# A change to a kernel

A Trainium2 kernel in raw Bass. Each change is traced through the code before it is run; then its result is given, and at the end why.

## The inputs

From the reference program:

~~~python
kernel_name = 'mk_lm_tower_d1_tok_ids1024_r4_835627'
~~~

The reference program's inputs, by name, type and shape:

~~~text
x: int32 [4, 512]
L0_tok_weight: float32 [256, 50257]
L0_tok_bias: float32 [256]
L0_attn_Wq: float32 [256, 128]
L0_attn_Wk: float32 [256, 128]
L0_attn_Wv: float32 [256, 256]
L0_attn_Wgk1: float32 [256, 16]
L0_attn_Wgk2: float32 [16, 128]
L0_attn_bgk2: float32 [128]
L0_attn_Wg: float32 [256, 256]
L0_attn_gnw: float32 [16]
L0_attn_Wo: float32 [256, 256]
L0_ffn_wq: float32 [256, 256]
L0_ffn_wk: float32 [256, 256]
L0_ffn_wv: float32 [256, 256]
L0_ffn_wo: float32 [256, 256]
L0_ffn_w_router: float32 [256, 8]
L0_ffn_wg: float32 [8, 256, 704]
L0_ffn_wu: float32 [8, 256, 704]
L0_ffn_wd: float32 [8, 704, 256]
L0_ffn_g1: float32 [256]
L0_ffn_g2: float32 [256]
~~~

## The kernel

This version passes the check below. Parts that the changes do not touch are left out, as marked.

~~~python
from contextlib import ExitStack
import numpy as np
import concourse.bass as bass
from concourse import mybir
ALU = mybir.AluOpType
ACT = mybir.ActivationFunctionType
AX = mybir.AxisListType
F32 = mybir.dt.float32
F16 = mybir.dt.float16
I32 = mybir.dt.int32
P = 128
B, T, D = 4, 512, 256
KC = D // P
TT = T // P
NT = B * TT
H = 16
DK, DV = 8, 16
HPG, G = 4, 4
LOW = 16
SUB = 64
HD = 16
VW = H * (HD + 1) + 32 - (HD + 1)
ST = 64
X, HID, TOP = 8, 704, 2
HC = [(c * P, min(P, HID - c * P)) for c in range(-(-HID // P))]
XT = (NT * P * TOP + X * (P - 1)) // P
ROWS = XT * P
# ... lines 28 to 30 left out
def shape_constants():
    i = np.arange(P)
    inv = 1.0 / 10000.0 ** (np.arange(0, HD, 2, dtype=np.float32) / HD)
    ang = np.einsum("i,j->ij", np.arange(T, dtype=np.float32), inv)
    cos = np.cos(np.concatenate([ang, ang], -1)).astype(np.float32)
    sin = np.sin(np.concatenate([ang, ang], -1)).astype(np.float32)
    sin[:, :HD // 2] *= -1
    tile = lambda a: np.ascontiguousarray(a.reshape(TT, P, HD).transpose(1, 0, 2).reshape(P, -1))
    gate = np.ones(T, np.float32)
    gate[::SUB] = 0
    rows = H * DK
    e_reset = np.ones((X, NT), np.float32)
    e_reset[:, 0] = 0
    f = lambda a: np.ascontiguousarray(a, np.float32)
    parts = [
        ("ident", f(np.eye(P))),
        ("upto", f(i[:, None] <= i[None, :])),
        ("before", f(i[:, None] < i[None, :])),
        ("ones", f(np.ones((P, P)))),
        ("cos", tile(cos)), ("sin", tile(sin)),
        ("powers", f(np.broadcast_to(np.float32(-0.5), (P, TT * H)))),
# ... lines 52 to 62 stand in the diff
        ("ident16", np.eye(P)),
        ("future_k", np.where(i[None, :] > i[:, None], NEVER, 0)),
        ("future_q", np.where(i[:, None] > i[None, :], NEVER, 0)),
    ]
    return packed(parts), packed(first), packed([(n, a.astype(np.float16)) for n, a in half])
def packed(parts):
# ... lines 69 to 72 left out
    return np.ascontiguousarray(np.concatenate([a for _, a in parts], 1)), where
UNROLL = True
CONST, CONST_FIRST, CONST_HALF = shape_constants()
class Arena:
    def __init__(self, tensor, words):
        self.tensor, self.words, self.at = tensor, words, 0
    def take(self, *shape, dtype=F32):
        n = int(np.prod(shape))
        words = n if dtype != F16 else n // 2
        assert self.at + words <= self.words, (self.at, words, self.words)
        ap = self.tensor[:, self.at:self.at + words]
        self.at += words
        if dtype != F32:
            ap = ap.bitcast(dtype)
        if len(shape) > 1:
            names = "abcd"[:len(shape)]
            ap = ap.rearrange(f"p ({' '.join(names)}) -> p {' '.join(names)}",
                              **{k: v for k, v in zip(names, shape)})
        return ap
def spread(ap, axis, n):
    ap = ap.unsqueeze(axis)
    shape = list(ap.shape)
    shape[axis] = n
    return ap.broadcast_to(shape)
def nds(t):
    return bass.ds(t, 1)
def repeat(eng, n, body):
    if UNROLL:
        for i in range(n):
            body(i)
    else:
        with eng.Fori(0, n) as i:
            body(i)
class Order:
    def __init__(self, eng, sem, base=0):
        self.eng, self.sem, self.base, self.n = eng, sem, base, 0
    def after(self, ins):
        self.n += 1
        ins.then_inc(self.sem, 1)
        self.eng.wait_ge(self.sem, self.base + self.n)
def linear_attention(nc, ctx, s):
    ar = Arena(s.scratch, s.scratch_words)
    xn = ar.take(TT, D)
    xT = ar.take(KC, T)
    z1T = ar.take(T)
    zb = ar.take(T)
    e1 = ar.take(T)
    ls = ar.take(T)
    e_in = ar.take(T)
    e_inv = ar.take(T)
    e_out = ar.take(T)
    qd = ar.take(TT, P)
    qi = ar.take(TT, P)
    qx = ar.take(HPG, TT, P)
    ka = ar.take(TT, P)
# ... lines 128 to 151 stand in the diff
    def _(eng):
        eng.wait_ge(s.ids_in, 16)
        for t in range(NT):
            nc.gpsimd.indirect_dma_start(
                out=s.h[:, t, :], out_offset=None, in_=s.table,
                in_offset=bass.IndirectOffsetOnAxis(ap=s.ids[:, t:t + 1], axis=0),
# ... lines 158 to 247 stand in the diff
                        m = eng.matmul(
                            ps[:, g, :].rearrange("p (j n) -> p j n", j=HPG)[:, :, i * SUB:(i + 1) * SUB],
                            k[32 * g:32 * g + 32, t, :], qx[32 * g:32 * g + 32, :, t, i * SUB:(i + 1) * SUB],
                            start=True, stop=True)
# ... lines 252 to 321 stand in the diff
            eng.tensor_tensor_scan(ls, c("subreset"), zb, 0.0, ALU.mult, ALU.add).then_inc(sem["ls"], 1)
            eng.wait_ge(sem["ls"], b + 1)
            ls_s = ls.rearrange("p (a n) -> p a n", n=SUB)
            eng.tensor_tensor(e_out.rearrange("p (a n) -> p a n", n=SUB),
# ... lines 326 to 332 stand in the diff
            kp = ps[:, 3, :].rearrange("p (t n) -> p t n", n=P)
            lo, hi = slice(0, SUB), slice(SUB, P)
# ... lines 335 to 385 stand in the diff
    n1 = ar.take(TT, D)
    n1T = ar.take(KC, T)
    qk = ar.take(2 * D)
    rot = ar.take(2 * D)
    sq = ar.take(TT, H, ST, dtype=F16)
    sk = ar.take(TT, H, ST, dtype=F16)
    qT = ar.take(H // 2, T, dtype=F16)
    kT = ar.take(H // 2, T, dtype=F16)
# ... lines 394 to 397 left out
    stats, mv, rn = ar.take(TT, 6), ar.take(TT, 2), ar.take(2, TT)
    ssq, r2 = ar.take(TT), ar.take(TT)
    oT = n1T
# ... lines 401 to 404 left out
    PER = 2 * X * KC // B
    heads = n1
    ps, c = s.psum, s.const
    at = {0: 0, 1: 4, 3: 7, 2: 8}
    block_of = lambda kt, qt: at[kt] + qt - kt
    names = ["mv", "rn", "n1", "n1Tp", "n1T", "qkp", "vp", "va", "rope", "hi", "stk", "sTp", "qT", "kT", "mp", "mx",
             "neg", "s2Tp", "q2T", "pp", "exp", "pv", "on", "oTp", "oT", "yp", "g", "ssq", "r2", "n2", "nTp",
             "nT", "lp", "lg", "qkr", "oq", "oqTp", "split", "w0", "w1", "dve", "act", "pool"]
    sem = {n: ctx.enter_context(nc.semaphore("att_" + n)) for n in names}
    block = ctx.enter_context(nc.Block())
    @block.gpsimd
    def _(eng):
        o = Order(eng, sem["pool"])
        def sequence(b):
            eng.wait_ge(sem["mv"], b + 1)
            eng.tensor_scalar(rn[:, 0, :], mv[:, :, 1], 1e-5, None, ALU.add).then_inc(sem["pool"], 1)
            eng.tensor_scalar(rn[:, 1, :], mv[:, :, 1], 1.0 + 1e-6, 1e-11, ALU.mult, ALU.add).then_inc(sem["pool"], 1)
            o.n += 2
            eng.wait_ge(sem["pool"], o.base + o.n)
            rf = rn.rearrange("p a t -> p (a t)")
            eng.tensor_tensor(rf, rf, c("powers")[:, 0:2 * TT], ALU.pow).then_inc(sem["rn"], 1)
            for n in range(PER):
                eng.wait_ge(sem[f"w{n % 2}"], 16 * (b * (PER // 2) + n // 2 + 1))
                w, w16, xk = stage[:, n % 2, :], (s.wg, s.wu)[n % 2], b * (PER // 2) + n // 2
                part = lambda i: w16[:, bass.ds(xk, 1), i, :].rearrange("p a n -> p (a n)")
                o.after(eng.tensor_scalar(w, w, W_SCALE, None, ALU.mult))
                o.after(eng.tensor_copy(part(0), w))
                eng.tensor_tensor(part(1), w, part(0), ALU.subtract).then_inc(sem["split"], 1)
            eng.wait_ge(sem["ssq"], (b + 1) * TT)
            o.after(eng.tensor_scalar(r2, ssq, 1.0 / D, 1e-6, ALU.mult, ALU.add))
            eng.tensor_tensor(r2, r2, c("powers")[:, 0:TT], ALU.pow).then_inc(sem["r2"], 1)
        repeat(eng, B, sequence)
    @block.sync
    def _(eng):
        def sequence(b):
            for n in range(PER):
                if b * PER + n >= 2:
                    eng.wait_ge(sem["split"], b * PER + n - 1)
                w, xk = s.wgu_dram[n % 2], b * (PER // 2) + n // 2
                eng.dma_start(stage[:, n % 2, :], w[bass.ds(xk, 1)].rearrange("a p n -> p (a n)"))\
                   .then_inc(sem[f"w{n % 2}"], 16)
        repeat(eng, B, sequence)
    @block.scalar
    def _(eng):
        o = Order(eng, sem["act"])
        def sequence(b):
            for k in range(KC):
                eng.wait_ge(sem["n1Tp"], b * KC + k + 1)
                eng.activation(n1T[:, k, :], ps[:, k, :], ACT.Copy).then_inc(sem["n1T"], 1)
            for t in range(TT):
                eng.wait_ge(sem["vp"], b * TT + t + 1)
                eng.activation(vh[:, t, :, 0:HD], ps[:, 4 + t % 2, 0:D].rearrange("p (h d) -> p h d", h=H),
                               ACT.Copy).then_inc(sem["va"], 1)
                eng.wait_ge(sem["rope"], b * TT + t + 1)
                hv = lambda a: a.rearrange("p (h d) -> p h d", h=H)
                two = lambda a: a.rearrange("p h (j d) -> p h j d", d=HD)
                eng.activation(two(sq[:, t, :, 0:2 * HD]), spread(hv(qk[:, 0:D]), 2, 2), ACT.Copy, scale=HD ** -0.5)\
                   .then_inc(sem["hi"], 1)
                eng.activation(two(sk[:, t, :, 0:3 * HD])[:, :, 0:3:2, :], spread(hv(qk[:, D:2 * D]), 2, 2), ACT.Copy)\
                   .then_inc(sem["hi"], 1)
# ... lines 465 to 473 left out
            for h in range(H):
# ... lines 475 to 477 left out
                src = ps[:, 3 * (h % 2):3 * (h % 2) + 3, :].rearrange("p a n -> p (a n)")[:, 0:10 * P]
                eng.activation(pT[:, h % 2, :], src, ACT.Exp).then_inc(sem["exp"], 1)
            for k in range(KC):
                eng.wait_ge(sem["oTp"], b * KC + k + 1)
                eng.activation(oT[:, k, :], ps[:, k, :], ACT.Copy).then_inc(sem["oT"], 1)
            for t in range(TT):
                eng.wait_ge(sem["g"], b * 2 + t // 2 + 1)
                eng.activation(rot[:, 0:D], x[:, t, :], ACT.Square, accum_out=ssq[:, t:t + 1]).then_inc(sem["ssq"], 1)
                eng.wait_ge(sem["ssq"], b * TT + t + 1)
            for k in range(KC):
                eng.wait_ge(sem["nTp"], b * KC + k + 1)
                eng.activation(nT[:, k, :], ps[:, 4 + k, :], ACT.Copy).then_inc(sem["nT"], 1)
        repeat(eng, B, sequence)
    @block.tensor
    def _(eng):
        eng.wait_ge(s.att_w_in, s.att_w_n)
        def sequence(b):
# ... lines 495 to 501 left out
            def project(t):
                if t >= 2:
                    eng.wait_ge(sem["qkr"], b * TT + t - 1)
                    eng.wait_ge(sem["va"], b * TT + t - 1)
                for k in range(KC):
                    m = eng.matmul(ps[:, 2 + t % 2, :], n1T[:, k, t * P:(t + 1) * P], s.wqkv[:, k, 0:2 * D],
                                   start=k == 0, stop=k == KC - 1)
                m.then_inc(sem["qkp"], 1)
                for k in range(KC):
                    m = eng.matmul(ps[:, 4 + t % 2, 0:D], n1T[:, k, t * P:(t + 1) * P], s.wqkv[:, k, 2 * D:3 * D],
                                   start=k == 0, stop=k == KC - 1)
                m.then_inc(sem["vp"], 1)
# ... lines 514 to 532 left out
            for t in range(TT):
                for a in range(H // 2):
# ... lines 535 to 537 left out
                    for r in range(2):
                        rows = slice(r * ST, (r + 1) * ST)
# ... lines 540 to 555 left out
            def scores(h):
                rows = slice((h % 2) * ST, (h % 2 + 1) * ST)
# ... lines 558 to 595 left out
            eng.wait_ge(sem["oT"], (b + 1) * KC)
            for t in range(TT):
# ... lines 598 to 600 left out
                if t % 2:
                    m.then_inc(sem["yp"], 1)
# ... lines 603 to 619 left out
    def _(eng):
        eng.wait_ge(s.att_w_in, s.att_w_n - 1)
        o = Order(eng, sem["dve"])
# ... lines 623 to 632 left out
        def sequence(b):
            row = lambda t: s.h[:, nds(b * TT + t), :].rearrange("p a d -> p (a d)")
            for t in range(TT):
                eng.bn_stats(stats[:, t, :], row(t)).then_inc(sem["dve"], 1)
            o.n += TT
            eng.wait_ge(sem["dve"], o.base + o.n)
# ... lines 639 to 643 left out
            m.then_inc(sem["mv"], 1)
            eng.wait_ge(sem["mv"], b + 1)
            eng.wait_ge(sem["dve"], o.base + o.n)
# ... lines 647 to 653 left out
            for t in range(TT):
                eng.wait_ge(sem["qkp"], b * TT + t + 1)
                if t:
                    eng.wait_ge(sem["hi"], b * TT * 2 + 2 * t)
                else:
                    eng.wait_ge(sem["hi"], b * TT * 2)
# ... lines 660 to 667 left out
                eng.tensor_tensor(qk, qk, rot, ALU.add).then_inc(sem["rope"], 1)
                eng.wait_ge(sem["rope"], b * TT + t + 1)
                o.after(eng.memset(sq[:, t, :, 3 * HD:3 * HD + 1], 0.0))
                eng.wait_ge(sem["hi"], (b * TT + t) * 2 + 2)
# ... lines 672 to 701 left out
            for i in range(2):
                eng.wait_ge(sem["yp"], b * 2 + i + 1)
                eng.tensor_tensor(x[:, 2 * i:2 * i + 2, :], x[:, 2 * i:2 * i + 2, :],
                                  ps[:, 2 + i, :].rearrange("p (t d) -> p t d", t=2), ALU.add).then_inc(sem["g"], 1)
            hb = s.h[:, bass.ds(b * TT, TT), :]
# ... lines 707 to 714 left out
            eng.tensor_copy(s.logits[:, bass.ds(b * TT, TT), :],
                            ps[:, 6, 0:TT * X].rearrange("p (t e) -> p t e", e=X)).then_inc(sem["lg"], 1)
        repeat(eng, B, sequence)
def routing(nc, ctx, s):
    ar = Arena(s.scratch, s.scratch_words)
    ar.at = s.wd_words
    stage = ar.take(DQ, DC, D)
    tx = lambda: ar.take(NT, X)
    eq, one1, one2, lg2, both, pref, tot = (tx() for _ in range(7))
# ... lines 724 to 727 left out
    cmp_t, own = ar.take(XT, X), ar.take(XT)
    tiles_i = ar.tensor[:, ar.at:ar.at + X].bitcast(I32)
    ps, c = s.psum, s.const
    names = ["both", "cnt", "slots", "e", "we", "dve", "pad", "wd0", "wd1", "wd2", "hi", "lo"]
    sem = {n: ctx.enter_context(nc.semaphore("route_" + n)) for n in names}
    block = ctx.enter_context(nc.Block())
    @block.vector
    def _(eng):
        o = Order(eng, sem["dve"])
# ... lines 737 to 747 left out
        eng.tensor_tensor(both, one1, one2, ALU.add).then_inc(sem["both"], 1)
        eng.tensor_tensor(w2s, m2, m1, ALU.subtract).then_inc(sem["e"], 1)
# ... lines 750 to 774 left out
        for n in range(X * DQ):
            eng.wait_ge(sem["hi"], n + 1)
            eng.scalar_tensor_tensor(s.wd[:, n * DC:(n + 1) * DC, 1, :], stage[:, n % DQ, :, :], W_SCALE,
                                     s.wd[:, n * DC:(n + 1) * DC, 0, :], ALU.mult, ALU.subtract).then_inc(sem["lo"], 1)
    @block.scalar
    def _(eng):
        eng.wait_ge(sem["e"], 1)
        eng.activation(w2s, w2s, ACT.Exp).then_inc(sem["we"], 1)
        for n in range(X * DQ):
            eng.wait_ge(sem[f"wd{n % DQ}"], 16 * DC * (n // DQ + 1))
            eng.activation(s.wd[:, n * DC:(n + 1) * DC, 0, :], stage[:, n % DQ, :, :], ACT.Copy, scale=W_SCALE)\
               .then_inc(sem["hi"], 1)
    @block.tensor
    def _(eng):
        eng.wait_ge(sem["both"], 1)
        rhs = both.rearrange("p t e -> p (t e)")
        eng.matmul(ps[:, 0, 0:NT * X], c("before"), rhs, start=True, stop=True)
        eng.matmul(ps[:, 1, 0:NT * X], c("ones"), rhs, start=True, stop=True).then_inc(sem["cnt"], 1)
    @block.sync
    def _(eng):
        eng.wait_ge(sem["pad"], 1)
        for n in range(X * DQ):
            x, q = divmod(n, DQ)
            if n >= DQ:
                eng.wait_ge(sem["lo"], n - DQ + 1)
# ... lines 800 to 803 left out
    def _(eng):
# ... lines 805 to 812 left out
def experts(nc, ctx, s):
    ar = Arena(s.scratch, s.scratch_words)
    ar.at = s.wd_words
# ... lines 816 to 818 left out
    xT = ar.take(2, 2, KC, P, dtype=F16)
# ... lines 820 to 822 left out
    ps, c = s.psum, s.const
    names = ["x0", "x1", "xTp", "xTh", "xT", "gp", "sil", "hid", "hTp", "hTh", "lo4", "hT", "yp", "y", "out0", "out1"]
    sem = {n: ctx.enter_context(nc.semaphore("exp_" + n)) for n in names}
    block = ctx.enter_context(nc.Block())
    rows = lambda dram, j: dram[bass.ds(j * P, P), :]
# ... lines 828 to 837 left out
    def _(eng):
        for r in range(2):
            eng.dma_start(xin[:, r, :], rows(s.rows, r)).then_inc(sem[f"x{r}"], 16)
        def tile(j, r, nth, first=False, last=False):
            if not (isinstance(j, int) and j + 2 >= XT):
                eng.wait_ge(sem["xTp"], j + 1)
                eng.dma_start(xin[:, r, :], rows(s.rows, j + 2)).then_inc(sem[f"x{r}"], 16)
            eng.wait_ge(sem["y"], j + 1)
            eng.dma_start(rows(s.results, j), y[:, r, :]).then_inc(sem[f"out{r}"], 16)
# ... lines 847 to 850 left out
    def _(eng):
        def load(r, nth):
# ... lines 853 to 855 left out
            m.then_inc(sem["xTp"], 1)
        def down(j, e, first=False):
# ... lines 858 to 867 left out
            m.then_inc(sem["yp"], 1)
        def expert(j):
            return eng.value_load(s.expert[0:1, bass.ds(j, 1)], min_val=0, max_val=X - 1)
        def tile(j, r, nth, first=False, last=False):
            e = expert(j)
            if first:
                load(0, 1)
            eng.wait_ge(sem["xT"], j + 1)
            for u in range(2):
                if not first:
                    eng.wait_ge(sem["hid"], 2 * j - 1 + u)
                for which, w in enumerate((s.wg, s.wu)):
                    n = 0
                    for k in range(KC):
                        for a, b in PRODUCTS:
                            n += 1
                            m = eng.matmul(ps[:, 2 * u + which, 0:HH], xT[:, r, a, k, :],
                                           w[:, bass.ds(e * KC + k, 1), b, u * HH:(u + 1) * HH]
                                           .rearrange("p a n -> p (a n)"), start=n == 1, stop=n == 3 * KC)
                m.then_inc(sem["gp"], 1)
            if not last:
                load(1 - r, nth)
            if not first:
                down(j - 1, expert(j - 1), first=isinstance(j, int) and j == 1)
            eng.wait_ge(sem["hid"], 2 * j + 2)
            for q, (h0, n) in enumerate(HC):
                m = eng.transpose(ps[0:n, 4 + q // 4, (q % 4) * P:(q % 4 + 1) * P], hid[:, r, h0:h0 + n], c("ident"))
            m.then_inc(sem["hTp"], 1)
            if last:
                down(j, e)
        turns(tile, eng)
    full = HID // P
# ... lines 900 to 902 left out
    def _(eng):
        def x_high(j, r):
            eng.wait_ge(sem["xTp"], j + 1)
            eng.activation(xT[:, r, 0, :, :], ps[:, 6, 0:D].rearrange("p (k n) -> p k n", k=KC), ACT.Copy)\
               .then_inc(sem["xTh"], 1)
        def tile(j, r, nth, first=False, last=False):
            if first:
                x_high(0, 0)
            for u in range(2):
                eng.wait_ge(sem["gp"], 2 * j + u + 1)
                eng.activation(hid[:, r, u * HH:(u + 1) * HH], ps[:, 2 * u, 0:HH], ACT.Silu, scale=1 / W_SCALE)\
                   .then_inc(sem["sil"], 1)
            if not last:
                x_high(j + 1, 1 - r)
            eng.wait_ge(sem["hTp"], j + 1)
            if not first:
                eng.wait_ge(sem["yp"], j)
            eng.activation(hT[:, 0, 0:full, :], chunk(full), ACT.Copy).then_inc(sem["hTh"], 1)
            eng.activation(hT[0:rest, 0, full, :], chunk(full + 1)[0:rest, full, :], ACT.Copy).then_inc(sem["hTh"], 1)
        turns(tile, eng)
    @block.vector
    def _(eng):
        def x_low(j, r):
            eng.wait_ge(sem["xTh"], j + 1)
            eng.tensor_tensor(xT[:, r, 1, :, :], ps[:, 6, 0:D].rearrange("p (k n) -> p k n", k=KC), xT[:, r, 0, :, :],
                              ALU.subtract).then_inc(sem["xT"], 1)
        def result(j, r, stored):
            eng.wait_ge(sem["yp"], j + 1)
# ... lines 931 to 933 left out
        def tile(j, r, nth, first=False, last=False):
            if first:
                x_low(0, 0)
            for u in range(2):
                eng.wait_ge(sem["sil"], 2 * j + u + 1)
                half = hid[:, r, u * HH:(u + 1) * HH]
                eng.scalar_tensor_tensor(half, ps[:, 2 * u + 1, 0:HH], 1 / W_SCALE, half, ALU.mult, ALU.mult)\
                   .then_inc(sem["hid"], 1)
            if not last:
                x_low(j + 1, 1 - r)
            if not first:
                result(j - 1, 1 - r, nth - 2)
            eng.wait_ge(sem["hTh"], 2 * j + 2)
            eng.tensor_tensor(hT[:, 1, 0:full, :], chunk(full), hT[:, 0, 0:full, :], ALU.subtract)\
               .then_inc(sem["lo4"], 1)
            eng.tensor_tensor(hT[0:rest, 1, full, :], chunk(full + 1)[0:rest, full, :], hT[0:rest, 0, full, :],
                              ALU.subtract).then_inc(sem["hT"], 1)
            if last:
                result(j, r, j // 2)
        turns(tile, eng)
def combine(nc, ctx, s, out):
    ar = Arena(s.scratch, s.scratch_words)
    got = ar.take(NT * TOP, D)
    names = ["y"]
    sem = {n: ctx.enter_context(nc.semaphore("comb_" + n)) for n in names}
# ... lines 959 to 963 left out
    def _(eng):
        for t in range(NT):
            for i in range(TOP):
                eng.indirect_dma_start(
                    out=got[:, t * TOP + i, :], out_offset=None, in_=s.results,
                    in_offset=bass.IndirectOffsetOnAxis(ap=s.slots[:, i, t:t + 1], axis=0)).then_inc(back[t], 16)
    @block.vector
    def _(eng):
# ... lines 972 to 979 left out
    def _(eng):
# ... lines 981 to 986 left out
def build(nc, a, out):
    s = Shared()
    with ExitStack() as ctx:
        sb = lambda name, shape, dt=F32: ctx.enter_context(nc.sbuf_tensor(name, shape, dt))
        sem = lambda name: ctx.enter_context(nc.semaphore(name))
        s.psum = ctx.enter_context(nc.psum_tensor("psum", [P, 8, 512], F32))
# ... lines 993 to 995 left out
        s.junk = sb("junk", [P, 4])
# ... lines 997 to 1000 left out
        const = sb("const", [P, CONST[0].shape[1]])
        const_half = sb("const_half", [P, CONST_HALF[0].shape[1]], F16)
# ... lines 1003 to 1005 left out
        s.ids = sb("ids", [P, NT], I32)
        s.table = a["table"]
        s.n2 = sb("n2", [P, NT, D])
        w3 = lambda name, n: sb(name, [P, KC, n])
        early = Arena(s.n2[:, :, :].rearrange("p t d -> p (t d)"), NT * D)
        s.gwq, s.gwk, s.wgk1, s.wvg, s.gwo = (early.take(KC, n) for n in (P, P, LOW, 2 * D, D))
        s.wgk2 = early.take(P)
        s.wg, s.wu = (sb(n, [P, X * KC, 2, HID], F16) for n in ("w_gate", "w_up"))
        s.wd_words = X * len(HC) * D
        s.wd = s.scratch[:, 0:s.wd_words].bitcast(F16).rearrange("p (q a n) -> p q a n", a=2, n=D)
        s.wgu_dram = [a[n].rearrange("x (k p) n -> (x k) p n", p=P) for n in ("wg", "wu")]
        s.wd_dram = a["wd"]
        sem_zero = sem("zero_set")
        s.rows = nc.dram_tensor("rows", [ROWS, D], F32).ap()
        s.results = nc.dram_tensor("results", [ROWS, D], F32).ap()
# ... lines 1021 to 1031 stand in the diff
        s.logits = sb("logits", [P, NT, X])
        s.wqkv, s.wo, s.wr = w3("wqkv", 3 * D), w3("wo", D), w3("wr", X)
        s.g1_t = sb("g1", [P, KC]); s.g1 = s.g1_t[:, :]
        s.g2_t = sb("g2", [P, D]); s.g2 = s.g2_t[:, :]
        s.ident16, s.future_k, s.future_q = (tables[n] for n in ("ident16", "future_k", "future_q"))
        s.att_w_in = sem("att_w_in")
        s.att_w_n = 16 * 7 + 1
        block = nc.Block()
        with block:
            @block.sync
            def _(eng):
                eng.dma_start(s.ids[:, :], a["ids"]).then_inc(s.ids_in, 16)
                for tile, name in ((const[:, :], "const"), (const_first, "const_first"), (const_half[:, :], "const_half")):
                    eng.dma_start(tile, a[name]).then_inc(s.const_in, 16)
                eng.dma_start(s.tok_bias, a["tok_bias"].partition_broadcast(P)).then_inc(s.vec_in, 16)
# ... lines 1047 to 1049 left out
                eng.dma_start(s.wgk1[:, :, :], kc("Wgk1")).then_inc(s.gla_w_in, 16)
                eng.dma_start(s.wgk2[0:LOW, :], a["Wgk2"]).then_inc(s.gla_w_in, 16)
                eng.dma_start(s.wvg[:, :, 0:D], kc("Wv")).then_inc(s.gla_w_in, 16)
                eng.dma_start(s.wvg[:, :, D:2 * D], kc("Wg")).then_inc(s.gla_w_in, 16)
                eng.dma_start(s.gwo[:, :, :], kc("Wo")).then_inc(s.gla_w_in, 16)
                for i, name in enumerate(("wq", "wk", "wv")):
                    eng.dma_start(s.wqkv[:, :, i * D:(i + 1) * D], kc(name)).then_inc(s.att_w_in, 16)
                eng.dma_start(s.wo[:, :, :], kc("wo")).then_inc(s.att_w_in, 16)
                eng.dma_start(s.wr[:, :, :], kc("w_router")).then_inc(s.att_w_in, 16)
# ... lines 1059 to 1065 stand in the diff
            def _(eng):
# ... lines 1067 to 1074 stand in the diff
            softmax_attention(nc, stage, s)
        with ExitStack() as stage:
            routing(nc, stage, s)
        with ExitStack() as stage:
            experts(nc, stage, s)
        with ExitStack() as stage:
            combine(nc, stage, s, out)
def kernel(**inputs):
    import concourse.bacc as bacc
    from concourse.bass_utils import run_bass_kernel_spmd as run
    src = {
        "ids": inputs["x"].reshape(NT, P).T,
        "table": inputs["L0_tok_weight"].T,
        "tok_bias": inputs["L0_tok_bias"],
        "const": CONST[0],
        "const_first": CONST_FIRST[0],
        "const_half": CONST_HALF[0],
    }
    for n in ("Wq", "Wk", "Wv", "Wgk1", "Wgk2", "bgk2", "Wg", "gnw", "Wo"):
        src[n] = inputs["L0_attn_" + n]
# ... lines 1095 to 1100 stand in the diff
    for name, v in src.items():
        v = np.ascontiguousarray(v)
        arrays["in_" + name] = v
        aps[name] = nc.dram_tensor("in_" + name, list(v.shape), mybir.dt.from_np(v.dtype), kind="ExternalInput").ap()
    out = nc.dram_tensor("out_y", [NT * P, D], F32, kind="ExternalOutput").ap()
    build(nc, aps, out)
    r = run(nc, [arrays], core_ids=[0])
    return r.results[0]["out_y"].reshape(B, T, D)
~~~

## The check

Each version is built for the chip and then run in the instruction-level simulator with its race detector on. The run must end, and the outputs must be finite and agree with the reference within bounds. A version can fail by a data race, a semaphore race, a deadlock, NaN or inf, wrong values, a read of memory that it has not written, or a refusal by the build. The simulator fills memory that was never written with NaN and refuses most reads of bytes that still belong to an earlier tile.

## Change 1, to the kernel above

~~~diff
--- before.py
+++ after.py
@@ -52,11 +52,14 @@
         ("rank8", f(np.broadcast_to(X - np.arange(X), (P, X)))),
         ("ereset", f(np.broadcast_to(e_reset.reshape(-1), (P, X * NT)))),
         ("xreset", f(np.broadcast_to(np.float32([0] + [1] * (X - 1)), (P, X)))),
+        ("eps", f(np.full((P, 1), 1e-5))),
         ("tileno", f(np.broadcast_to(np.arange(XT), (P, XT)))),
     ]
+    heads = i // DV
     first = [
         ("subreset", f(np.broadcast_to(gate, (P, T)))),
         ("headblock", f(np.arange(rows)[:, None] // DK == np.arange(H * DV)[None, :] // DV)),
+        ("headmean", f((heads[:, None] == heads[None, :]) / DV)),
         ("headmask", f((np.arange(rows)[:, None] // DK) % HPG == np.arange(HPG)[None, :])),
     ]
     half = [
@@ -128,24 +131,23 @@
     kb = ar.take(TT, P)
     ks = ar.take(TT, P)
     ksT = ar.take(TT, P)
-    vg = ar.take(TT, 2 * D)
+    vz = ar.take(TT, H // 2, 4, DV)
     att = ar.take(2, HPG, P)
-    state = ar.take(D)
+    state = ar.take(2, D)
     dstate = ar.take(D)
     dec = ar.take(TT)
-    th = ar.take(D)
-    sq = ar.take(D)
-    og = ar.take(TT, D)
-    ogT = xT
+    th = e_out
+    sg = ar.take(KC, T)
+    ogT = ar.take(KC, T)
     stats = ar.take(TT, 6)
     mv = ar.take(TT, 2)
     rstd = ar.take(TT)
-    ms = ar.take(H)
-    rms = ar.take(H)
     ps, c = s.psum, s.const
-    names = ["h", "mv", "rstd", "xn", "xTp", "xT", "z1p", "z1", "gkp", "qp", "kp", "vgp", "vg", "zb", "lsig",
-             "ls", "dout", "exps", "kst", "qx", "ksTp", "ksT", "ap", "att", "sp", "sadd", "op", "sq", "th", "ms",
-             "rms", "og", "ogTp", "ogT", "yp", "y", "dve", "act", "pool", "zeros"]
+    oT = lambda k: ps[:, 4 + k, :]
+    v_of = lambda t: vz[:, t, :, 0:4:3, :]
+    names = ["h", "mv", "rstd", "xn", "xTp", "xT", "z1p", "z1", "gkp", "qp", "kp", "vp", "v", "gp", "th", "sg", "zb",
+             "lsig", "ls", "dout", "exps", "kst", "qx", "ksTp", "ksT", "ap", "att", "used", "sp", "sadd", "oT", "sq",
+             "msp", "ln", "rinv", "og", "yp", "dve", "act", "pool"]
     sem = {n: ctx.enter_context(nc.semaphore("gla_" + n)) for n in names}
     block = ctx.enter_context(nc.Block())
     @block.gpsimd
@@ -158,90 +160,109 @@
             ).then_inc(s.rows_in[t // TT], 16)
         eng.wait_ge(s.const_in, 48)
         o = Order(eng, sem["pool"])
-        def sequence(b):
+        for b in range(B):
             eng.wait_ge(sem["mv"], b + 1)
+            if b:
+                eng.wait_ge(sem["xn"], b * TT)
             o.after(eng.tensor_scalar(rstd, mv[:, :, 1], 1e-5, None, ALU.add))
             eng.tensor_tensor(rstd, rstd, c("powers")[:, 0:TT], ALU.pow).then_inc(sem["rstd"], 1)
-            for t in range(TT):
-                eng.wait_ge(sem["ms"], b * TT + t + 1)
-                o.after(eng.tensor_scalar(rms, ms, 1.0 / DV, 1e-5, ALU.mult, ALU.add))
-                eng.tensor_tensor(rms, rms, c("powers")[:, 0:H], ALU.pow).then_inc(sem["rms"], 1)
-                eng.wait_ge(sem["rms"], b * TT + t + 1)
-        repeat(eng, B, sequence)
     @block.scalar
     def _(eng):
+        eng.wait_ge(s.const_in, 48)
         o = Order(eng, sem["act"])
-        def sequence(b):
+        def x_and_low_rank(b):
             for k in range(KC):
                 eng.wait_ge(sem["xTp"], b * KC + k + 1)
                 eng.activation(xT[:, k, :], ps[:, k, :], ACT.Copy).then_inc(sem["xT"], 1)
             eng.wait_ge(sem["z1p"], b + 1)
-            eng.activation(z1T[0:LOW, :], ps[0:LOW, 4, :], ACT.Copy).then_inc(sem["z1"], 1)
-            for t in range(TT):
-                eng.wait_ge(sem["vgp"], b * TT + t + 1)
-                eng.activation(vg[:, t, :], ps[:, 6 + t % 2, :], ACT.Copy).then_inc(sem["vg"], 1)
+            eng.activation(z1T[0:LOW, :], ps[0:LOW, 6, :], ACT.Copy).then_inc(sem["z1"], 1)
+        def decays(b):
             eng.wait_ge(sem["zb"], b + 1)
             o.after(eng.activation(e1, zb, ACT.Abs))
             o.after(eng.activation(e1, e1, ACT.Exp, scale=-1.0))
             eng.activation(e1, e1, ACT.Ln, bias=1.0).then_inc(sem["lsig"], 1)
+            for t in range(TT):
+                eng.wait_ge(sem["vp"], b * TT + t + 1)
+                eng.activation(v_of(t), ps[:, t // 2, t % 2 * D:(t % 2 + 1) * D].rearrange(
+                    "p (a j d) -> p a j d", j=2, d=DV), ACT.Copy).then_inc(sem["v"], 1)
             eng.wait_ge(sem["ls"], b + 1)
             eng.activation(e_in, ls, ACT.Exp, scale=1.0 / 16).then_inc(sem["exps"], 1)
             eng.activation(e_inv, ls, ACT.Exp, scale=-1.0 / 16).then_inc(sem["exps"], 1)
             eng.wait_ge(sem["dout"], b + 1)
             eng.activation(e_out, e_out, ACT.Exp, scale=1.0 / 16).then_inc(sem["exps"], 1)
             eng.wait_ge(sem["ksTp"], b + 1)
-            eng.activation(ksT, ps[:, 6, :].rearrange("p (t n) -> p t n", t=TT), ACT.Copy).then_inc(sem["ksT"], 1)
-            for t in range(TT):
-                eng.wait_ge(sem["op"], b * TT + t + 1)
-                if t:
-                    eng.wait_ge(sem["ms"], b * TT + t)
+            eng.activation(ksT, ps[:, 0, :].rearrange("p (t n) -> p t n", t=TT), ACT.Copy).then_inc(sem["ksT"], 1)
+            for k in range(KC):
+                eng.wait_ge(sem["gp"], b * KC + k + 1)
+                if k:
+                    eng.wait_ge(sem["sg"], b * KC + k)
                 else:
-                    eng.wait_ge(sem["ms"], b * TT)
-                eng.activation(sq, ps[:, 4 + t % 2, 0:D], ACT.Square).then_inc(sem["sq"], 1)
-                eng.wait_ge(sem["og"], b * TT + t)
-                eng.activation(th, vg[:, t, D:2 * D], ACT.Tanh, scale=0.5).then_inc(sem["th"], 1)
-            for k in range(KC):
-                eng.wait_ge(sem["ogTp"], b * KC + k + 1)
-                eng.activation(ogT[:, k, :], ps[:, k, :], ACT.Copy).then_inc(sem["ogT"], 1)
-        repeat(eng, B, sequence)
+                    eng.wait_ge(sem["kst"], b + 1)
+                eng.activation(th, ps[:, 6 + k, :], ACT.Tanh, scale=0.5).then_inc(sem["th"], 1)
+        def one_over_rms(b):
+            for k in range(KC):
+                eng.wait_ge(sem["msp"], b * KC + k + 1)
+                eng.activation(ogT[:, k, :], ps[:, 2 + k, :], ACT.Ln, bias=c("eps")).then_inc(sem["ln"], 1)
+            for k in range(KC):
+                eng.wait_ge(sem["ln"], b * KC + k + 1)
+                eng.activation(ogT[:, k, :], ogT[:, k, :], ACT.Exp, scale=-0.5).then_inc(sem["rinv"], 1)
+        x_and_low_rank(0)
+        for b in range(B):
+            decays(b)
+            for k in range(KC):
+                eng.wait_ge(sem["oT"], b + 1)
+                if b:
+                    eng.wait_ge(sem["yp"], b * 2)
+                eng.activation(ogT[:, k, :], oT(k), ACT.Square).then_inc(sem["sq"], 1)
+            if b + 1 < B:
+                x_and_low_rank(b + 1)
+            one_over_rms(b)
     @block.tensor
     def _(eng):
         eng.wait_ge(s.const_in, 48)
-        def sequence(b):
+        def transposes(b):
             for k in range(KC):
                 for t in range(TT):
                     if k == 0:
                         eng.wait_ge(sem["xn"], b * TT + t + 1)
                     m = eng.transpose(ps[:, k, t * P:(t + 1) * P], xn[:, t, k * P:(k + 1) * P], c("ident"))
                 m.then_inc(sem["xTp"], 1)
+        def project(bank, w, n, name):
+            for k in range(KC):
+                m = eng.matmul(ps[0:n, bank, :], w[:, k, :], xT[:, k, :], start=k == 0, stop=k == KC - 1)
+            m.then_inc(sem[name], 1)
+        def gate_projections(b):
             eng.wait_ge(s.gla_w_in, s.gla_w_n)
             eng.wait_ge(sem["xT"], (b + 1) * KC)
-            def project(bank, w, n, name):
-                for k in range(KC):
-                    m = eng.matmul(ps[0:n, bank, :], w[:, k, :], xT[:, k, :], start=k == 0, stop=k == KC - 1)
-                m.then_inc(sem[name], 1)
-            project(4, s.wgk1, LOW, "z1p")
+            project(6, s.wgk1, LOW, "z1p")
+        def projections(b):
+            eng.wait_ge(sem["z1"], b + 1)
+            eng.matmul(ps[:, 7, :], s.wgk2[0:LOW, :], z1T[0:LOW, :], start=True, stop=True).then_inc(sem["gkp"], 1)
+            if b:
+                eng.wait_ge(sem["ln"], b * KC)
             project(2, s.gwq, P, "qp")
             project(3, s.gwk, P, "kp")
-            eng.wait_ge(sem["z1"], b + 1)
-            eng.matmul(ps[:, 5, :], s.wgk2[0:LOW, :], z1T[0:LOW, :], start=True, stop=True).then_inc(sem["gkp"], 1)
-            for t in range(TT):
-                if t >= 2:
-                    eng.wait_ge(sem["vg"], b * TT + t - 1)
+            for t in range(TT):
                 for k in range(KC):
-                    m = eng.matmul(ps[:, 6 + t % 2, :], xT[:, k, t * P:(t + 1) * P], s.wvg[:, k, :],
-                                   start=k == 0, stop=k == KC - 1)
-                m.then_inc(sem["vgp"], 1)
-            eng.wait_ge(sem["vg"], (b + 1) * TT)
+                    m = eng.matmul(ps[:, t // 2, t % 2 * D:(t % 2 + 1) * D], xT[:, k, t * P:(t + 1) * P],
+                                   s.wvg[:, k, 0:D], start=k == 0, stop=k == KC - 1)
+                m.then_inc(sem["vp"], 1)
+            project(6, s.wvg[:, :, D:D + P], P, "gp")
+            eng.wait_ge(sem["zb"], b + 1)
+            project(7, s.wvg[:, :, D + P:2 * D], P, "gp")
+        def chunks(b):
+            eng.wait_ge(sem["v"], (b + 1) * TT)
             eng.wait_ge(sem["kst"], b + 1)
             for t in range(TT):
-                m = eng.transpose(ps[:, 6, t * P:(t + 1) * P], ks[:, t, :], c("ident"))
+                m = eng.transpose(ps[:, 0, t * P:(t + 1) * P], ks[:, t, :], c("ident"))
             m.then_inc(sem["ksTp"], 1)
             eng.wait_ge(sem["qx"], b + 1)
             eng.wait_ge(sem["ksT"], b + 1)
+            if b:
+                eng.wait_ge(sem["h"], b * 2)
             for t in range(TT):
                 def scores(g):
-                    n = (t * G + g)
+                    n = t * G + g
                     if t:
                         eng.wait_ge(sem["att"], b * TT * G + n - G + 1)
                     for i, k in enumerate((ka, kb)):
@@ -252,70 +273,88 @@
                     m.then_inc(sem["ap"], 1)
                 scores(0)
                 scores(1)
-                ob = ps[:, 4 + t % 2, 0:D]
-                if t >= 2:
-                    eng.wait_ge(sem["og"], b * TT + t - 1)
-                if t:
-                    eng.wait_ge(sem["sadd"], b * (TT - 1) + t)
-                    eng.matmul(ob, qi[:, t, :], state, start=True, stop=True, skip_group_check=True)
                 if t < TT - 1:
-                    eng.matmul(ps[:, 7, 0:D], ksT[:, t, :], vg[:, t, 0:D], start=True, stop=True).then_inc(sem["sp"], 1)
+                    if t == 0:
+                        eng.wait_ge(sem["sg"], (b + 1) * KC)
+                    eng.matmul(ps[:, 7, 0:D], ksT[:, t, :], v_of(t), start=True, stop=True).then_inc(sem["sp"], 1)
+                cols = slice(t * P, (t + 1) * P)
                 for g in range(G):
                     eng.wait_ge(sem["att"], b * TT * G + t * G + g + 1)
                     for j in range(HPG):
-                        h = g * HPG + j
-                        m = eng.matmul(ob[:, h * DV:(h + 1) * DV], att[:, g % 2, j, :], vg[:, t, h * DV:(h + 1) * DV],
-                                       start=t == 0, stop=True, skip_group_check=True)
-                    m.then_inc(sem["y"], 1)
+                        pair = (g * HPG + j) // 2
+                        rows = slice(32 * (pair % 4), 32 * (pair % 4) + 32)
+                        m = eng.matmul(ps[rows, 4 + pair // 4, cols],
+                                       vz[:, t, pair, 2 * (j % 2):2 * (j % 2) + 2, :].rearrange("p a d -> p (a d)"),
+                                       att[:, g % 2, j, :], start=j % 2 == 0, stop=True, skip_group_check=True)
+                    m.then_inc(sem["used"], 1)
                     if g + 2 < G:
                         scores(g + 2)
-                eng.wait_ge(sem["y"], b * TT * G + t * G + G)
-                eng.sem_inc(sem["op"], 1)
-            for k in range(KC):
-                for t in range(TT):
-                    if k == 0:
-                        eng.wait_ge(sem["og"], b * TT + t + 1)
-                    m = eng.transpose(ps[:, k, t * P:(t + 1) * P], og[:, t, k * P:(k + 1) * P], c("ident"))
-                m.then_inc(sem["ogTp"], 1)
-            eng.wait_ge(sem["ogT"], (b + 1) * KC)
+                if t:
+                    eng.wait_ge(sem["sadd"], b * (TT - 1) + t)
+                    for k in range(KC):
+                        m = eng.matmul(ps[:, 4 + k, cols], state[:, t % 2, k * P:(k + 1) * P], qi[:, t, :],
+                                       start=False, stop=True, skip_group_check=True)
+            m.then_inc(sem["oT"], 1)
+        def mean_squares(b):
+            for k in range(KC):
+                eng.wait_ge(sem["sq"], b * KC + k + 1)
+                eng.matmul(ps[:, 2 + k, :], c("headmean"), ogT[:, k, :], start=True, stop=True)\
+                   .then_inc(sem["msp"], 1)
+        def outputs(b):
+            eng.wait_ge(sem["og"], (b + 1) * KC)
             for t in range(TT):
                 for k in range(KC):
-                    m = eng.matmul(ps[:, 2 + t // 2, (t % 2) * D:(t % 2 + 1) * D], ogT[:, k, t * P:(t + 1) * P],
+                    m = eng.matmul(ps[:, 4 + t // 2, (t % 2) * D:(t % 2 + 1) * D], ogT[:, k, t * P:(t + 1) * P],
                                    s.gwo[:, k, :], start=k == 0, stop=k == KC - 1)
                 if t % 2:
                     m.then_inc(sem["yp"], 1)
-            eng.wait_ge(sem["h"], (b + 1) * 2)
-        repeat(eng, B, sequence)
+        transposes(0)
+        gate_projections(0)
+        projections(0)
+        for b in range(B):
+            chunks(b)
+            eng.wait_ge(sem["att"], (b + 1) * TT * G)
+            if b + 1 < B:
+                transposes(b + 1)
+            mean_squares(b)
+            if b + 1 < B:
+                gate_projections(b + 1)
+                projections(b + 1)
+            outputs(b)
     @block.vector
     def _(eng):
         eng.wait_ge(s.const_in, 48)
-        eng.memset(ka[:, :, SUB:P], 0.0).then_inc(sem["zeros"], 1)
-        eng.wait_ge(sem["zeros"], 1)
+        o = Order(eng, sem["dve"])
+        o.after(eng.memset(ka[:, :, SUB:P], 0.0))
+        o.after(eng.memset(vz[:, :, :, 1:3, :], 0.0))
         eng.wait_ge(s.vec_in, s.vec_n)
-        o = Order(eng, sem["dve"])
-        def sequence(b):
-            hb = s.h[:, bass.ds(b * TT, TT), :]
+        def moments(b):
+            hb = s.h[:, b * TT:(b + 1) * TT, :]
             eng.wait_ge(s.rows_in[b], 16 * TT)
             o.after(eng.tensor_tensor(hb, hb, spread(s.tok_bias, 1, TT), ALU.add))
             for t in range(TT):
-                eng.bn_stats(stats[:, t, :], s.h[:, bass.ds(b * TT + t, 1), :].rearrange("p a d -> p (a d)"))\
-                   .then_inc(sem["dve"], 1)
-                o.n += 1
-            eng.wait_ge(sem["dve"], o.base + o.n)
+                eng.bn_stats(stats[:, t, :], s.h[:, b * TT + t, :]).then_inc(sem["dve"], 1)
+            o.n += TT
+            eng.wait_ge(sem["dve"], o.n)
             for t in range(TT):
                 m = eng.bn_aggr(mv[:, t, :], stats[:, t, :])
                 if t < TT - 1:
                     m.then_inc(sem["dve"], 1)
-                    o.n += 1
-            eng.wait_ge(sem["dve"], o.base + o.n)
+            o.n += TT - 1
+            eng.wait_ge(sem["dve"], o.n)
             m.then_inc(sem["mv"], 1)
+        def layernorm(b):
             eng.wait_ge(sem["mv"], b + 1)
             eng.wait_ge(sem["rstd"], b + 1)
-            for t in range(TT):
-                eng.tensor_scalar(xn[:, t, :], s.h[:, bass.ds(b * TT + t, 1), :].rearrange("p a d -> p (a d)"),
-                                  mv[:, t, 0:1], rstd[:, t:t + 1], ALU.subtract, ALU.mult).then_inc(sem["xn"], 1)
+            if b:
+                eng.wait_ge(sem["xTp"], b * KC)
+            for t in range(TT):
+                eng.tensor_scalar(xn[:, t, :], s.h[:, b * TT + t, :], mv[:, t, 0:1], rstd[:, t:t + 1],
+                                  ALU.subtract, ALU.mult).then_inc(sem["xn"], 1)
+        def gate_bias(b):
             eng.wait_ge(sem["gkp"], b + 1)
-            eng.tensor_scalar(zb, ps[:, 5, :], s.bgk2, None, ALU.add).then_inc(sem["zb"], 1)
+            eng.tensor_scalar(zb, ps[:, 7, :], s.bgk2, None, ALU.add).then_inc(sem["zb"], 1)
+        def queries_and_keys(b):
             eng.wait_ge(sem["zb"], b + 1)
             eng.wait_ge(sem["lsig"], b + 1)
             o.after(eng.scalar_tensor_tensor(zb, zb, 0.0, e1, ALU.min, ALU.subtract))
@@ -326,7 +365,7 @@
                               ls_s[:, :, SUB - 1:SUB].broadcast_to([P, T // SUB, SUB]), ls_s,
                               ALU.subtract).then_inc(sem["dout"], 1)
             ei, ev, eo = (x.rearrange("p (t n) -> p t n", n=P) for x in (e_in, e_inv, e_out))
-            eng.wait_ge(sem["exps"], (b + 1) * 3)
+            eng.wait_ge(sem["exps"], b * 3 + 2)
             eng.wait_ge(sem["qp"], b + 1)
             o.after(eng.scalar_tensor_tensor(qd, ps[:, 2, :].rearrange("p (t n) -> p t n", n=P), DK ** -0.5, ei,
                                              ALU.mult, ALU.mult))
@@ -335,51 +374,74 @@
             eng.wait_ge(sem["kp"], b + 1)
             o.after(eng.tensor_tensor(ka[:, :, lo], kp[:, :, lo], ev[:, :, lo], ALU.mult))
             o.after(eng.tensor_tensor(kb[:, :, hi], kp[:, :, hi], ev[:, :, hi], ALU.mult))
+            eng.wait_ge(sem["exps"], (b + 1) * 3)
             o.after(eng.tensor_tensor(kb[:, :, lo], kp[:, :, lo], eo[:, :, lo], ALU.mult))
             o.after(eng.tensor_tensor(ks[:, :, hi], kp[:, :, hi], eo[:, :, hi], ALU.mult))
             eng.tensor_tensor(ks[:, :, lo], kb[:, :, lo], ei[:, :, P - 1:P].broadcast_to([P, TT, SUB]),
                               ALU.mult).then_inc(sem["kst"], 1)
-            o.after(eng.tensor_copy(qi[:, :, lo], qd[:, :, lo]))
-            o.after(eng.tensor_tensor(qi[:, :, hi], qd[:, :, hi], ei[:, :, SUB - 1:SUB].broadcast_to([P, TT, SUB]),
-                                      ALU.mult))
-            o.after(eng.tensor_tensor(dec.unsqueeze(2), ei[:, :, SUB - 1:SUB], ei[:, :, P - 1:P], ALU.mult))
+            eng.wait_ge(sem["kst"], b + 1)
             for j in range(HPG):
                 m = eng.tensor_scalar(qx[:, j, :, :], qd, c("headmask")[:, j:j + 1], None, ALU.mult)
                 if j < HPG - 1:
                     o.after(m)
             m.then_inc(sem["qx"], 1)
+            o.after(eng.tensor_copy(qi[:, :, lo], qd[:, :, lo]))
+            o.after(eng.tensor_tensor(qi[:, :, hi], qd[:, :, hi], ei[:, :, SUB - 1:SUB].broadcast_to([P, TT, SUB]),
+                                      ALU.mult))
+            o.after(eng.tensor_tensor(dec.unsqueeze(2), ei[:, :, SUB - 1:SUB], ei[:, :, P - 1:P], ALU.mult))
+        def gate(b):
+            for k in range(KC):
+                eng.wait_ge(sem["th"], b * KC + k + 1)
+                eng.scalar_tensor_tensor(sg[:, k, :], th, 1.0, ps[:, 6 + k, :], ALU.add, ALU.mult)\
+                   .then_inc(sem["sg"], 1)
+                eng.wait_ge(sem["sg"], b * KC + k + 1)
+        def chunks(b):
             for t in range(TT):
                 for g in range(G):
                     n = t * G + g
                     eng.wait_ge(sem["ap"], b * TT * G + n + 1)
                     if n >= 2:
-                        eng.wait_ge(sem["y"], b * TT * G + n - 1)
+                        eng.wait_ge(sem["used"], b * TT * G + n - 1)
                     eng.tensor_tensor(att[:, g % 2, :, :], ps[:, g, :].rearrange("p (j n) -> p j n", j=HPG),
                                       spread(c("upto"), 1, HPG), ALU.mult).then_inc(sem["att"], 1)
                     if g == 1 and t < TT - 1:
                         eng.wait_ge(sem["sp"], b * (TT - 1) + t + 1)
-                        own = dstate if t else state
+                        own = dstate if t else state[:, 1, :]
                         m = eng.tensor_tensor(own, ps[:, 7, 0:D], c("headblock"), ALU.mult)
                         if t:
                             o.after(m)
-                            m = eng.scalar_tensor_tensor(state, state, dec[:, t:t + 1], dstate, ALU.mult, ALU.add)
+                            m = eng.scalar_tensor_tensor(state[:, (t + 1) % 2, :], state[:, t % 2, :],
+                                                         dec[:, t:t + 1], dstate, ALU.mult, ALU.add)
                         m.then_inc(sem["sadd"], 1)
                         eng.wait_ge(sem["sadd"], b * (TT - 1) + t + 1)
-                eng.wait_ge(sem["sq"], b * TT + t + 1)
-                eng.tensor_reduce(ms, sq.rearrange("p (h d) -> p h d", h=H), AX.X, ALU.add).then_inc(sem["ms"], 1)
-                eng.wait_ge(sem["th"], b * TT + t + 1)
-                o.after(eng.scalar_tensor_tensor(og[:, t, :], th, 1.0, vg[:, t, D:2 * D], ALU.add, ALU.mult))
-                o.after(eng.tensor_tensor(og[:, t, :], og[:, t, :], s.gnw_half, ALU.mult))
-                eng.wait_ge(sem["rms"], b * TT + t + 1)
-                hv = lambda a: a.rearrange("p (h d) -> p h d", h=H)
-                o.after(eng.tensor_tensor(hv(og[:, t, :]), hv(og[:, t, :]), spread(rms, 2, DV), ALU.mult))
-                eng.tensor_tensor(og[:, t, :], ps[:, 4 + t % 2, 0:D], og[:, t, :], ALU.mult).then_inc(sem["og"], 1)
+                if b + 1 < B and t == 1:
+                    moments(b + 1)
+                if b + 1 < B and t == 2:
+                    layernorm(b + 1)
+        def normalise(b):
+            for k in range(KC):
+                eng.wait_ge(sem["rinv"], b * KC + k + 1)
+                o.after(eng.scalar_tensor_tensor(ogT[:, k, :], oT(k), s.gnw_half, ogT[:, k, :], ALU.mult, ALU.mult))
+                eng.tensor_tensor(ogT[:, k, :], ogT[:, k, :], sg[:, k, :], ALU.mult).then_inc(sem["og"], 1)
+        def add_outputs(b):
             for i in range(2):
                 eng.wait_ge(sem["yp"], b * 2 + i + 1)
-                hh = s.h[:, bass.ds(b * TT + 2 * i, 2), :]
-                eng.tensor_tensor(hh, hh, ps[:, 2 + i, :].rearrange("p (t d) -> p t d", t=2),
+                hh = s.h[:, b * TT + 2 * i:b * TT + 2 * i + 2, :]
+                eng.tensor_tensor(hh, hh, ps[:, 4 + i, :].rearrange("p (t d) -> p t d", t=2),
                                   ALU.add).then_inc(sem["h"], 1)
-        repeat(eng, B, sequence)
+        moments(0)
+        layernorm(0)
+        gate_bias(0)
+        for b in range(B):
+            queries_and_keys(b)
+            gate(b)
+            if b:
+                add_outputs(b - 1)
+            chunks(b)
+            if b + 1 < B:
+                gate_bias(b + 1)
+            normalise(b)
+        add_outputs(B - 1)
 def softmax_attention(nc, ctx, s):
     ar = Arena(s.scratch, s.scratch_words)
     x = ar.take(TT, D)
@@ -1021,11 +1083,11 @@
         s.slots, s.expert = sb("slots", [P, TOP, NT], I32), sb("expert", [P, XT], I32)
         w_choice = sb("w_choice", [P, TOP, NT]); s.w = w_choice[:, :, :]
         s.rows_out, s.rows_zeroed = sem("rows_out"), sem("rows_zeroed")
-        s.tok_bias, s.gnw_half, zero = (early.take(D) for _ in range(3))
+        s.tok_bias, zero = (early.take(D) for _ in range(2))
         const_first = early.take(CONST_FIRST[0].shape[1])
         table_views(const_first, CONST_FIRST)
         s.bgk2_t = sb("bgk2", [P, 1]); s.bgk2 = s.bgk2_t[:, :]
-        gnw = sb("gnw", [P, DV])
+        s.gnw_t = sb("gnw", [P, 1]); s.gnw_half = s.gnw_t[:, :]
         s.ids_in, s.const_in, s.gla_w_in, s.vec_in = sem("ids_in"), sem("const_in"), sem("gla_w_in"), sem("vec_in")
         s.rows_in = [sem(f"rows_in{b}") for b in range(B)]
         s.gla_w_n, s.vec_n = 16 * 7, 16 * 3 + 1
@@ -1059,7 +1121,7 @@
                 eng.dma_start(s.g1, a["g1"]).then_inc(s.att_w_in, 16)
                 eng.dma_start(s.g2, a["g2"].partition_broadcast(P)).then_inc(s.att_w_in, 16)
                 eng.dma_start(s.bgk2, a["bgk2"]).then_inc(s.vec_in, 16)
-                eng.dma_start(gnw[:, :], a["gnw"].partition_broadcast(P)).then_inc(s.vec_in, 16)
+                eng.dma_start(s.gnw_half, a["gnw"]).then_inc(s.vec_in, 16)
                 eng.wait_ge(sem_zero, 1)
                 eng.dma_start(s.rows.rearrange("(j p) d -> p j d", p=P), spread(zero, 1, XT)).then_inc(s.rows_zeroed, 16)
             @block.vector
@@ -1067,8 +1129,7 @@
                 eng.memset(s.junk[:, :], 0.0)
                 eng.memset(zero, 0.0).then_inc(sem_zero, 1)
                 eng.wait_ge(s.vec_in, 48)
-                eng.tensor_scalar(s.gnw_half.rearrange("p (h d) -> p h d", h=H), spread(gnw[:, :], 1, H), 0.5, None,
-                                  ALU.mult).then_inc(s.vec_in, 1)
+                eng.tensor_scalar(s.gnw_half, s.gnw_half, 0.5, None, ALU.mult).then_inc(s.vec_in, 1)
         with ExitStack() as stage:
             linear_attention(nc, stage, s)
         with ExitStack() as stage:
@@ -1095,6 +1156,7 @@
     for n in ("wq", "wk", "wv", "wo", "w_router", "g1", "g2", "wg", "wu", "wd"):
         src[n] = inputs["L0_ffn_" + n]
     src["g1"] = src["g1"].reshape(KC, P).T
+    src["gnw"] = np.tile(src["gnw"], P // DV).reshape(P, 1)
     src["bgk2"] = src["bgk2"].reshape(P, 1)
     nc = bacc.Bacc("TRN2", target_bir_lowering=False, num_devices=1)
     arrays, aps = {}, {}
~~~

### Trace

1. Hunks in order.
- Constants: adds `eps` [128,1], `headmean` [128,128].
- Arena: `vg` becomes `vz` (4,8,4,16); `state` gets two slots; `th = e_out`; new `sg`, `ogT`; `sq`, `og`, `ms`, `rms` go; semaphores renamed.
- gpsimd: the rms work goes; `xn` wait added.
- scalar: v copies from banks 0/1, tanh from 6/7, Square from 4/5, Ln/Exp from 2/3.
- tensor: transposed outputs in banks 4/5, next batch's projections pulled ahead.
- vector: split into functions, `moments(b+1)`/`layernorm(b+1)` inside `chunks(b)`.
- build/kernel: `gnw` becomes [128,1], tiled on the host; `early` loses one D.

2. Space. `early` holds 16·256 = 4096 words: weights 256+256+32+1024+512+128 = 2208, two vectors 512, `const_first` 512+256+128+4 = 900, total 3620. It fits. The linear arena grows by 4608−3872 = 736 words; the `scratch_words` line is left out, so whether it fits cannot be told.

3. Do new operands make sense? `vz[:, :, :, 1:3, :]` is zeroed with `o.after`, and `v_of` fills slots 0 and 3. For even j the weights are slots 0,1 = [v,0]; for odd j slots 2,3 = [0,v]. Each is 32 columns, so head h lands at row 16h mod 128 of bank 4+h//8. Host tiling puts `gnw[d]` at row p with p%16=d, and both k share it. `headmean` is symmetric. The scalar queue now waits `s.const_in` 48 before `c("eps")`. `vec_in` still gets three DMAs and one increment. The vector instructions reading oT or the gate take one PSUM tensor each.

4. Accumulation bits. For one t and pair, j even has `start=True` on 32 rows: bits of that bank and quadrant clear, then its columns are set; j odd adds. The state matmul with `start=False` follows all pairs of that t, so bits of columns t are set in all four quadrants and it adds. The next t clears bits but not data, and columns of earlier t are never added to again. The Trainium skill says `first_mm` clears bits only, per bank and quadrant, which agrees.

5. State slots. t=0 writes slot 1; t=1 writes slot 0 from 1; t=2 writes slot 1 from 0. PE reads slot 1 at t=1; could the t=2 write overtake that? Vector waits `sp` = b·3+3, which PE issues after the t=1 state matmul, and matmuls complete in order. Closed.

6. Bank 7 under `sp`. Does `sp` of t=1 overwrite before vector read t=0? PE at t=0, g=3 waited for `att` 4; vector issues `att` 3 only after its wait on `sadd`. Closed. For t=0, the `sg` wait covers the gate reads of 6 and 7. `gkp` of b+1 comes after `sadd` 3b+3, awaited at t=3.

7. Aliased `th`/`e_out`. The first tanh waits `kst` b+1, after every `eo` read; the second waits `sg` 2b+1. The next `dout` write follows vector's own `sg` wait. Closed. `ogT`: Square waits `yp` 2b; Ln over slice k waits `msp`, the read of its square; Exp waits `ln`; normalise waits `rinv`.

8. Look-ahead buffers. `layernorm(b+1)` waits `xTp` (b+1)·2 before rewriting `xn`; `rstd` is rewritten after `xn` (b+1)·4. `xT` is rewritten after `xTp` of b+1, which PE issues behind `projections(b)`. `vz` is rewritten after `vp` of b+1, behind `chunks(b)`. Counts of `dve`: two memsets, then 1+4+3 per batch, matching the `o.n` additions.

9. Cycles? After `chunks(b)`, PE runs transposes, mean_squares (needs `sq`), z1p (needs `xT`), then projections (need `z1`, `ln`, and `zb` before bank 7). Scalar gives `sq`, `xT`, `z1`, `ln`, `rinv` in that order. Vector gives `zb` before normalise, then `og`. PE `outputs(b)` follows, then vector queries, gate and add_outputs; `h` 2(b+1) releases `chunks(b+1)`. `ksTp` needs only `v` and `kst`. No cycle.

10. Bank reuse by batch. `transposes(b+1)` over banks 0/1 waits all `att`; `qp`/`kp` over 2/3 wait `ln`; `ksTp` into bank 0 waits `v` 4(b+1); output products in 4/5 wait `og`. Across phases each is ordered.

11. Within the v projection: t=0 and t=1 both target bank `t // 2` = 0, columns 0:256 and 256:512; t=2,3 share bank 1. PE increments `vp` after every t: `m.then_inc(sem["vp"], 1)`, and the next t has no wait. Scalar does `wait_ge(sem["vp"], b * TT + t + 1)`, then reads `ps[:, t // 2, t % 2 * D:...]`. At b=0, `vp`=1 lets ACT read bank 0 columns 0:256 on all 128 partitions while PE may be writing columns 256:512 of the same bank. The same holds at `vp`=3 in bank 1.

12. Does something else order them? Scalar first waits `zb` b+1, but that descends from `gkp`, issued before `qp`, `kp` and `vp`. Abs, Exp and Ln only delay the read. The removed `vgp` code used `6 + t % 2` and a `vg` wait, so reader and writer sat in different banks. `outputs` signals only at `if t % 2`, after both halves. No line does this for `vp`. The bytes are disjoint, yet the Trainium skill's PSUM page says a TensorE write and a ScalarE read of one bank and quadrant collide even at disjoint columns, and asks for guarding by bank.

13. Does timing keep them apart? PE has four 512-column fp32 matmuls, then eight of 256; scalar has three 512-wide activations, with any table loads. The spans are comparable, so scalar can arrive while t=1 or t=3 is being written; nothing excludes it.

14. Weighing. Values, spaces seen, counts and the pipeline close. The one open access pair is the ACT copy of v against PE's next half in banks 0 and 1, unordered in each batch. A detector that goes by bank should report it; one that goes by bytes would let the version through. The forecast is a PSUM bank conflict, with real doubt.

Verdict before the run: it fails with a data race (chance of passing: 47 in 100).

### Result

The version failed with a data race.

~~~text
PsumBankConflict: PSUM bank conflict (core 0): Activation READ(psum) and the earlier PE WRITE(psum) both use PSUM bank 0, partitions 0-31, and nothing orders them: the earlier instruction is PE instruction #19 and engine Activation is only synchronized with PE instructions through #17.
Prior Instruction I-383 :  PE Matmult out=[dt.float32@psum_set+256:[[4096, 128], [1, 256]]] in=[dt.float32@n2_set+1056:[[4096, 128], [1, 256]], dt.float32@scratch_set+1664:[[17536, 128], [1, 128]]] start_tensor_calc=False stop_tensor_calc=True tile_size=(128, 128) tile_position=(0, 0)  update:S[gla_vp]++1
Current Instruction I-182 : ACT Activation wait:S[gla_vp]>=1 out=[dt.float32@scratch_set+10752:[[17536, 128], [64, 8], [48, 2], [1, 16]]] in=[dt.float32@psum_set:[[4096, 128], [1, 256]], 0, 1, 0] func=ActivationFunctionType.Copy  update:S[gla_v]++1
~~~

## Trying a fix

Step 11 found this: I-383, PE #19, writes bank 0 from word 256 while I-182 reads it after `gla_vp` 1, covered only through #17. A repair can signal `vp` once both halves of a bank are written and recount the Activation wait, which also mends bank 1.

~~~diff
--- before.py
+++ after.py
@@ -183,5 +183,5 @@
             eng.activation(e1, e1, ACT.Ln, bias=1.0).then_inc(sem["lsig"], 1)
             for t in range(TT):
-                eng.wait_ge(sem["vp"], b * TT + t + 1)
+                eng.wait_ge(sem["vp"], b * 2 + t // 2 + 1)
                 eng.activation(v_of(t), ps[:, t // 2, t % 2 * D:(t % 2 + 1) * D].rearrange(
                     "p (a j d) -> p a j d", j=2, d=DV), ACT.Copy).then_inc(sem["v"], 1)
@@ -247,5 +247,6 @@
                     m = eng.matmul(ps[:, t // 2, t % 2 * D:(t % 2 + 1) * D], xT[:, k, t * P:(t + 1) * P],
                                    s.wvg[:, k, 0:D], start=k == 0, stop=k == KC - 1)
-                m.then_inc(sem["vp"], 1)
+                if t % 2:
+                    m.then_inc(sem["vp"], 1)
             project(6, s.wvg[:, :, D:D + P], P, "gp")
             eng.wait_ge(sem["zb"], b + 1)
~~~

Each batch now raises `vp` twice, at t=1 and t=3; the copies wait for 2b+1 twice and 2b+2 twice, so each starts after its whole bank is written. PE waits for no copy between the halves, so no cycle appears. Only the Activation queue reads the linear phase's `vp`. Copies of bank 0 may run beside writes of bank 1. The main risk is a later fault that the first one hid, though the other bank handovers retraced as ordered. Chance of passing: 85 in 100.

The patched version passed the check.

The run confirms that every `v` copy now follows both writes of its bank, in the simulator; the patched version was not run on a chip. The patch cures the fault in banks 0 and 1 alike. It gives up only the overlap of the t=0 and t=2 copies with the other half's matmuls; the change is otherwise kept. The two hunks were run together, and no other printed place needs mending.

## Why change 1 failed

The deciding rule is on the Trainium skill's PSUM page, and the checker enforces it: two engines must not use one bank and quadrant at once, even at disjoint columns. On a chip an overlap raises `PSUM_COLLISION`, with mostly wrong data read; whether the timing makes these two overlap there was not tested. Before the change, `ps[:, 6 + t % 2, :]` with its `vg` wait kept neighbouring t in different banks.

The trace in hindsight. The forecast was right. Step 11 decided it, finding the shared bank and the per-t increment; step 12 ruled out `zb` as the missing order.

Step 8 has a false count: "two memsets, then 1+4+3 per batch". Those 8 belong to `moments` alone. `queries_and_keys` adds 12 `dve` increments, `chunks` 2 and `normalise` 2, so a batch has 24. Each is counted in `o.n`, so the conclusion stands. Step 1's "Ln/Exp from 2/3" is wrong for Exp: only Ln reads banks 2 and 3, and that Exp reads and writes `ogT`; step 7 has it right.

Step 13's "spans are comparable" is a guess, and the verdict did not need it. Step 2 left open whether the arena fits because the `scratch_words` line is left out; the build raised no space error. The doubt in step 14, bank or bytes, is settled: the checker goes by bank and 32 partitions. The patched version's pass supports the conclusions of steps 3 to 10 in the simulator.

To carry over. When a change packs two matmul outputs into one PSUM bank and the same quadrants, check that no matmul can write there while another engine reads. Either the reader waits for a semaphore raised after the last of those writes, or the next write waits for the read; a semaphore raised after the half that is read is not enough alone.
